# Rework of the LSTM step: cell state through PSUM, new Vector engine order, copy of the transposed x moved to the Scalar engine and projection spread one piece per step

A Trainium2 kernel in raw Bass, reviewed for correctness before it was run.

## The reference

~~~python
import numpy as np
import jax
import jax.numpy as jnp
def _softmax(x, axis=-1):
    return jax.nn.softmax(x, axis=axis)
def _gelu(x):
    return jax.nn.gelu(x, approximate=True)
def _silu(x):
    return jax.nn.silu(x)
def _sigmoid(x):
    return jax.nn.sigmoid(x)
def _layernorm(x, axis=-1, eps=1e-05):
    m = jnp.mean(x, axis=axis, keepdims=True)
    v = jnp.var(x, axis=axis, keepdims=True)
    return (x - m) / jnp.sqrt(v + eps)
def _scatter_add(tgt, idx, src, axis=0):
    return tgt.at[idx].add(src)
def _segment_sum(src, seg, n):
    return jax.ops.segment_sum(src, seg, n)
kernel_name = 'mk_cond_resid_d1_seqx_r4_b29770'
def setup_inputs(seed: int=0):
    np.random.seed(seed)
    _w = jnp.asarray
    def _rec_inputs():
        import jax
        import jax.numpy as jnp
        _rk = jax.random.key(seed)
        x = -0.000125 + 0.9999 * jax.random.normal(jax.random.fold_in(_rk, 1), (8, 256, 256), jnp.float32)
        _lenS = 256 - jax.random.randint(jax.random.fold_in(_rk, 7), (8,), 0, max(1, 256 // 4) + 1, jnp.int32)
        _lenS2 = 256 - jax.random.randint(jax.random.fold_in(_rk, 8), (8,), 0, max(1, 256 // 4) + 1, jnp.int32)
        cond_1024 = -0.00493535 + 1.00056 * jax.random.normal(jax.random.fold_in(_rk, 11), (8, 256), jnp.float32)
        return (x, cond_1024)
    x, cond_1024 = _rec_inputs()
    def _L0_cond_setup():
        import jax, jax.numpy as jnp
        import numpy as np
        def _lstm(x, h0, Wx, Wh, b):
            H = h0.shape[1]
            xW = jnp.einsum('ntd,dk->ntk', x, Wx) + b
            c0 = jnp.zeros_like(h0)
            def step(carry, xw_t):
                prev_h, prev_c = carry
                a = xw_t + prev_h @ Wh
                i = jax.nn.sigmoid(a[:, :H])
                f = jax.nn.sigmoid(a[:, H:2 * H])
                o = jax.nn.sigmoid(a[:, 2 * H:3 * H])
                g = jnp.tanh(a[:, 3 * H:])
                next_c = f * prev_c + i * g
                next_h = o * jnp.tanh(next_c)
                return ((next_h, next_c), next_h)
            _, hs = jax.lax.scan(step, (h0, c0), jnp.swapaxes(xW, 0, 1))
            return jnp.swapaxes(hs, 0, 1)
        key = jax.random.key(seed)
        k_x, k_h0, k_wx, k_wh = jax.random.split(key, 4)
        N, T, D, H = (64, 128, 256, 256)
        x = jax.random.normal(k_x, (N, T, D), dtype=jnp.float32)
        h0 = jax.random.normal(k_h0, (N, H), dtype=jnp.float32)
        Wx = jax.random.normal(k_wx, (D, 4 * H), dtype=jnp.float32) / jnp.sqrt(jnp.float32(D))
        Wh = jax.random.normal(k_wh, (H, 4 * H), dtype=jnp.float32) / jnp.sqrt(jnp.float32(H))
        b = jnp.zeros((4 * H,), dtype=jnp.float32)
        return {'x': x, 'h0': h0, 'Wx': Wx, 'Wh': Wh, 'b': b}
    _L0_cond_all = _L0_cond_setup()
    _L0_cond_in = {k: v for k, v in _L0_cond_all.items() if k in ('Wx', 'Wh', 'b')}
    del _L0_cond_all
    return {'x': x, 'cond_1024': cond_1024, 'L0_cond_Wx': _L0_cond_in['Wx'], 'L0_cond_Wh': _L0_cond_in['Wh'], 'L0_cond_b': _L0_cond_in['b']}
def reference(x, cond_1024, L0_cond_Wx, L0_cond_Wh, L0_cond_b):
    import jax
    import jax.numpy as jnp
    def _L0_cond_ref(x, h0, Wx, Wh, b):
        import jax, jax.numpy as jnp
        import numpy as np
        def _lstm(x, h0, Wx, Wh, b):
            H = h0.shape[1]
            xW = jnp.einsum('ntd,dk->ntk', x, Wx) + b
            c0 = jnp.zeros_like(h0)
            def step(carry, xw_t):
                prev_h, prev_c = carry
                a = xw_t + prev_h @ Wh
                i = jax.nn.sigmoid(a[:, :H])
                f = jax.nn.sigmoid(a[:, H:2 * H])
                o = jax.nn.sigmoid(a[:, 2 * H:3 * H])
                g = jnp.tanh(a[:, 3 * H:])
                next_c = f * prev_c + i * g
                next_h = o * jnp.tanh(next_c)
                return ((next_h, next_c), next_h)
            _, hs = jax.lax.scan(step, (h0, c0), jnp.swapaxes(xW, 0, 1))
            return jnp.swapaxes(hs, 0, 1)
        return _lstm(x, h0, Wx, Wh, b)
    x = x + _L0_cond_ref(x, cond_1024, L0_cond_Wx, L0_cond_Wh, L0_cond_b)
    return x
_drawn_inputs = setup_inputs
def setup_inputs(seed=0):
    import zlib
    import numpy as np
    out = dict(_drawn_inputs(seed))
    spreads = {'L0_cond_b': (0.0, 0.1)}
    factors = {'cond_1024': 4.727}
    for name, (base, spread) in spreads.items():
        noise = np.random.default_rng([zlib.crc32(name.encode()), seed]).standard_normal(out[name].shape)
        drawn = base * np.exp(spread * noise) if base else spread * noise
        out[name] = jnp.asarray(drawn.astype(out[name].dtype))
    for name, factor in factors.items():
        out[name] = (out[name] * factor).astype(out[name].dtype)
    return out
~~~

## The kernel before

This version passed the check below.

~~~python
from contextlib import ExitStack
import concourse.bass as bass
from concourse import mybir
F32 = mybir.dt.float32
ALU = mybir.AluOpType
ACT = mybir.ActivationFunctionType
def lstm_residual_kernel(nc, x, cond, Wx, Wh, b, out):
    N, T, D = x.shape
    HID = cond.shape[1]
    P = 128
    NG = 4
    U = 32
    NQ = P // U
    NC = HID // P
    COLS = NG * NC * U
    IFG = 3 * U
    PARTS = [slice(0, IFG), slice(IFG, 2 * IFG), slice(2 * IFG, COLS)]
    GATE_AT = [0, U, 2 * IFG, 2 * U]
    GATE_STEP = [IFG, IFG, U, IFG]
    BLOCK = 8
    NBLK = T // BLOCK
    ROWS = N * BLOCK
    assert D == HID and NC == 2 and NC * ROWS == P and T % BLOCK == 0
    x_blocks = x.rearrange("n (k t) d -> k n t d", t=BLOCK)
    x_quads = x.rearrange("n (k t) (g j) -> k g n t j", t=BLOCK, g=NQ)
    out_quads = out.rearrange("n (k t) (g j) -> k g n t j", t=BLOCK, g=NQ)
    with ExitStack() as ctx:
        def sb(name, shape, dt=F32):
            return ctx.enter_context(nc.sbuf_tensor(name, shape, dt))
        def pb(name):
            return ctx.enter_context(nc.psum_tensor(name, [P, 512], F32))
        def sem(name):
            return ctx.enter_context(nc.semaphore(name))
        wx_in = sb("wx_in", [P, NC, NG * HID])
        wh_in = sb("wh_in", [P, NC, NG * HID])
        wx = sb("wx", [P, NC, NQ, COLS])
        wh = sb("wh", [P, NC, NQ, COLS])
        b_all = sb("b_all", [P, NG * HID])
        bias = sb("bias", [P, 2, COLS])
        ident = sb("ident", [P, P])
        pick = sb("pick", [P, BLOCK, 2, N])
        x_rows = sb("x_rows", [ROWS, D])
        xT = sb("xT", [P, NC, ROWS])
        xproj = sb("xproj", [P, 2, COLS])
        h_rows = sb("h_rows", [P, BLOCK, NC, U])
        h0_rows = sb("h0_rows", [P, NC, U])
        hT = sb("hT", [P, NC, U])
        xy = sb("xy", [P, BLOCK, NC, U])
        gates = sb("gates", [P, 2, NC, 4 * U])
        tanh_o = sb("tanh_o", [P, NC, U])
        products = sb("products", [P, NC, 2 * U])
        tanh_c = sb("tanh_c", [P, NC, U])
        gates_ps = [[pb(f"gates_ps{k}{part}") for part in range(len(PARTS))] for k in range(2)]
        proj_ps = pb("proj_ps")
        xT_ps = pb("xT_ps")
        wx_loaded = sem("wx_loaded")
        wh_loaded = sem("wh_loaded")
        b_loaded = sem("b_loaded")
        h0_loaded = sem("h0_loaded")
        x_loaded = sem("x_loaded")
        xy_loaded = sem("xy_loaded")
        y_stored = sem("y_stored")
        zeros_set = sem("zeros_set")
        ps_zeroed = sem("ps_zeroed")
        ident_set = sem("ident_set")
        pick_set = sem("pick_set")
        wx_scaled = sem("wx_scaled")
        wh_scaled = sem("wh_scaled")
        bias_set = sem("bias_set")
        h0_scaled = sem("h0_scaled")
        x_turned = sem("x_turned")
        xT_ready = sem("xT_ready")
        proj_done = sem("proj_done")
        proj_ready = sem("proj_ready")
        injected = sem("injected")
        ifg_done = [sem(f"ifg_done{c}") for c in range(NC)]
        o_done = sem("o_done")
        tanh_done = [sem(f"tanh_done{c}") for c in range(NC)]
        products_done = [sem(f"products_done{c}") for c in range(NC)]
        c_ready = [sem(f"c_ready{c}") for c in range(NC)]
        tanh_c_done = [sem(f"tanh_c_done{c}") for c in range(NC)]
        h_rows_done = [sem(f"h_rows_done{c}") for c in range(NC)]
        hT_ready = [sem(f"hT_ready{c}") for c in range(NC)]
        y_ready = sem("y_ready")
        block = ctx.enter_context(nc.Block())
        @block.sync
        def _(sp):
            def load_x(k):
                sp.dma_start(x_rows[:, :], x_blocks[k]).then_inc(x_loaded, 16)
            def load_xy(k):
                for g in range(NQ):
                    sp.dma_start(xy[U * g:U * g + N, :, :, :].rearrange("p t c u -> p t (c u)"),
                                 x_quads[k, g]).then_inc(xy_loaded, 16)
            def store_y(k):
                sp.wait_ge(y_ready, 2 * k + 2)
                for g in range(NQ):
                    sp.dma_start(out_quads[k, g],
                                 xy[U * g:U * g + N, :, :, :].rearrange("p t c u -> p t (c u)")).then_inc(y_stored, 16)
            load_x(0)
            sp.dma_start(wx_in[:, :, :], Wx.rearrange("(c p) k -> p c k", p=P)).then_inc(wx_loaded, 16)
            sp.dma_start(b_all[:, :], b.partition_broadcast(P)).then_inc(b_loaded, 16)
            sp.wait_ge(zeros_set, 3)
            for g in range(NQ):
                sp.dma_start(h0_rows[U * g:U * g + N, :, :].rearrange("p c u -> p (c u)"),
                             cond[:, 2 * U * g:2 * U * (g + 1)]).then_inc(h0_loaded, 16)
            load_xy(0)
            sp.wait_ge(x_turned, 1)
            load_x(1)
            def swap_xy(k):
                store_y(k)
                sp.wait_ge(y_stored, 16 * NQ * (k + 1))
                load_xy(k + 1)
            with sp.Fori(0, NBLK - 2) as k:
                sp.wait_ge(x_turned, k + 2)
                load_x(k + 2)
                swap_xy(k)
            swap_xy(NBLK - 2)
            store_y(NBLK - 1)
            sp.wait_ge(y_stored, 16 * NQ * NBLK)
        @block.gpsimd
        def _(pool):
            nc.gpsimd.memset(ident[:, :], 0.0).then_inc(ident_set, 1)
            pool.wait_ge(ident_set, 1)
            nc.gpsimd.affine_select(out=ident[:, :], in_=ident[:, :], compare_op=ALU.not_equal, fill=1.0,
                                    base=0, pattern=[[-1, P]], channel_multiplier=1).then_inc(ident_set, 1)
            pool.wait_ge(ident_set, 2)
            for hi in range(2):
                nc.gpsimd.tensor_copy(pick[:, :, hi, :],
                                      ident[:, ROWS * hi:ROWS * (hi + 1)].rearrange("p (n t) -> p t n", n=N)
                                      ).then_inc(pick_set, 1)
        def gate_columns(w, q):
            a, d = GATE_AT[q], GATE_STEP[q]
            if d == U:
                return w[..., a:a + 2 * U].rearrange("... (c u) -> ... c u", c=NC)
            return w[..., 0:NC * d].rearrange("... (c d) -> ... c d", c=NC)[..., a:a + U]
        def scaled(w_out, w_in, c, q):
            return (gate_columns(w_out[:, c, :, :], q),
                    w_in[:, c, HID * q:HID * (q + 1)].rearrange("p (g c u) -> p g c u", g=NQ, c=NC))
        WX_SCALE = [0.5, 0.5, 0.5, 1.0]
        WH_SCALE = [0.25, 0.25, 0.25, 0.5]
        @block.scalar
        def _(act):
            for g in range(NQ):
                act.dma_start(wh_in[U * g:U * (g + 1), :, :],
                              Wh[2 * U * g:2 * U * (g + 1), :].rearrange("(c u) k -> u c k", c=NC)).then_inc(wh_loaded, 16)
            act.wait_ge(wx_loaded, 16)
            for q in range(NG):
                nc.scalar.mul(*scaled(wx, wx_in, 1, q), WX_SCALE[q]).then_inc(wx_scaled, 1)
            act.wait_ge(wh_loaded, 16 * NQ)
            for q in range(NG):
                nc.scalar.mul(*scaled(wh, wh_in, 1, q), WH_SCALE[q]).then_inc(wh_scaled, 1)
            def step(k, s):
                t = BLOCK * k + s
                for c in range(NC):
                    act.wait_ge(ifg_done[c], t + 1)
                    nc.scalar.activation(gates[:, s % 2, c, 0:IFG], gates_ps[s % 2][c][:, 0:IFG],
                                         ACT.Tanh).then_inc(tanh_done[c], 1)
                act.wait_ge(o_done, t + 1)
                nc.scalar.activation(tanh_o[:, :, :], gates_ps[s % 2][2][:, 0:NC * U].rearrange("p (c u) -> p c u", c=NC),
                                     ACT.Tanh)
                for c in range(NC):
                    act.wait_ge(c_ready[c], t + 1)
                    nc.scalar.activation(tanh_c[:, c, :], gates[:, (s + 1) % 2, c, 3 * U:4 * U], ACT.Tanh,
                                         scale=0.5).then_inc(tanh_c_done[c], 1)
            with act.Fori(0, NBLK) as k:
                for s in range(BLOCK):
                    step(k, s)
        @block.vector
        def _(dve):
            def copy_xT(k):
                dve.wait_ge(x_turned, k + 1)
                nc.vector.tensor_copy(xT[:, :, :], xT_ps[:, 0:NC * ROWS].rearrange("p (c r) -> p c r", c=NC)
                                      ).then_inc(xT_ready, 1)
            def copy_proj(k, gg):
                nc.vector.tensor_tensor(xproj[:, gg, :], proj_ps[:, COLS * gg:COLS * (gg + 1)], bias[:, gg, :],
                                        ALU.add).then_inc(proj_ready, 1)
            def add_x(k, part):
                steps_of = slice(BLOCK // 2 * part, BLOCK // 2 * (part + 1))
                xv = xy[:, steps_of, :, :].rearrange("p t c u -> p (t c u)")
                nc.vector.scalar_tensor_tensor(out=xv, in0=h_rows[:, steps_of, :, :].rearrange("p t c u -> p (t c u)"),
                                               scalar=0.5, in1=xv, op0=ALU.mult, op1=ALU.add).then_inc(y_ready, 1)
            def state(k, s, c):
                t = BLOCK * k + s
                G = gates[:, s % 2, c, :]
                dve.wait_ge(tanh_done[c], t + 1)
                nc.vector.scalar_tensor_tensor(out=products[:, c, :], in0=G[:, 0:2 * U], scalar=1.0,
                                               in1=G[:, 2 * U:4 * U], op0=ALU.add, op1=ALU.mult).then_inc(products_done[c], 1)
                dve.wait_ge(products_done[c], t + 1)
                nc.vector.scalar_tensor_tensor(out=gates[:, (s + 1) % 2, c, 3 * U:4 * U], in0=products[:, c, U:2 * U],
                                               scalar=0.5, in1=products[:, c, 0:U], op0=ALU.mult,
                                               op1=ALU.add).then_inc(c_ready[c], 1)
            def hidden(k, s, c):
                t = BLOCK * k + s
                dve.wait_ge(tanh_c_done[c], t + 1)
                nc.vector.scalar_tensor_tensor(out=h_rows[:, s, c, :], in0=tanh_o[:, c, :], scalar=1.0,
                                               in1=tanh_c[:, c, :], op0=ALU.add, op1=ALU.mult).then_inc(h_rows_done[c], 1)
                dve.wait_ge(h_rows_done[c], t + 1)
                nc.vector.transpose(hT[:, c, :], h_rows[:, s, c, :]).then_inc(hT_ready[c], 1)
            def steps(k, last=False):
                for s in range(BLOCK):
                    for c in range(NC):
                        state(k, s, c)
                    for c in range(NC):
                        hidden(k, s, c)
                    if s == 0 and not last:
                        copy_xT(k + 1)
                    if s == BLOCK // 2:
                        dve.wait_ge(xy_loaded, 16 * NQ * (k + 1))
                        add_x(k, 0)
                    if s == BLOCK - 2 and not last:
                        dve.wait_ge(proj_done, k + 2)
                        dve.wait_ge(injected, BLOCK * (k + 1))
                        copy_proj(k + 1, 0)
                        copy_proj(k + 1, 1)
                    if s == BLOCK - 1:
                        dve.wait_ge(h_rows_done[1], BLOCK * (k + 1))
                        add_x(k, 1)
            nc.vector.memset(h0_rows[:, :, :], 0.0).then_inc(zeros_set, 1)
            nc.vector.memset(xy[:, :, :, :], 0.0).then_inc(zeros_set, 1)
            nc.vector.memset(gates[:, 0, :, 3 * U:4 * U], 0.0).then_inc(zeros_set, 1)
            for k in range(2):
                for bank in gates_ps[k]:
                    nc.vector.memset(bank[:, 0:IFG], 0.0).then_inc(ps_zeroed, 1)
            dve.wait_ge(x_turned, 1)
            copy_xT(0)
            dve.wait_ge(b_loaded, 16)
            for hi in range(2):
                part = slice(ROWS * hi, ROWS * (hi + 1))
                for q in range(NG):
                    at = HID * q + 4 * U * hi
                    nc.vector.tensor_scalar(gate_columns(bias[part, :, :], q),
                                            b_all[part, at:at + 4 * U].rearrange("p (g c u) -> p g c u", g=2, c=NC),
                                            WX_SCALE[q], None, ALU.mult).then_inc(bias_set, 1)
            dve.wait_ge(h0_loaded, 16 * NQ)
            nc.vector.tensor_scalar(h0_rows[:, :, :], h0_rows[:, :, :], 2.0, None, ALU.mult).then_inc(h0_scaled, 1)
            dve.wait_ge(h0_scaled, 1)
            for c in range(NC):
                nc.vector.transpose(hT[:, c, :], h0_rows[:, c, :]).then_inc(hT_ready[c], 1)
            dve.wait_ge(wx_loaded, 16)
            for q in range(NG):
                nc.vector.tensor_scalar(*scaled(wx, wx_in, 0, q), WX_SCALE[q], None, ALU.mult).then_inc(wx_scaled, 1)
            dve.wait_ge(wh_loaded, 16 * NQ)
            for q in range(NG):
                nc.vector.tensor_scalar(*scaled(wh, wh_in, 0, q), WH_SCALE[q], None, ALU.mult).then_inc(wh_scaled, 1)
            dve.wait_ge(bias_set, 2 * NG)
            dve.wait_ge(proj_done, 1)
            copy_proj(0, 0)
            copy_proj(0, 1)
            dve.wait_ge(zeros_set, 3)
            with dve.Fori(0, NBLK - 1) as k:
                steps(k)
            steps(NBLK - 1, last=True)
        @block.tensor
        def _(pe):
            def turn_x():
                for c in range(NC):
                    last = nc.tensor.transpose(xT_ps[:, c * ROWS:(c + 1) * ROWS], x_rows[:, c * P:(c + 1) * P],
                                               ident[0:ROWS, 0:ROWS])
                last.then_inc(x_turned, 1)
            PIECES = [(gg, part, c, hi) for gg in range(2) for part in range(2) for c in range(NC) for hi in range(2)]
            SHARE = [0, 3, 6, 9, 12, 14, 16]
            def project(first, last):
                for gg, part, c, hi in PIECES[first:last]:
                    at = COLS // 2 * part
                    mm = nc.tensor.matmul(proj_ps[ROWS * hi:ROWS * (hi + 1), COLS * gg + at:COLS * gg + at + COLS // 2],
                                          xT[:, c, :], wx[:, c, 2 * hi + gg, at:at + COLS // 2],
                                          start=(c == 0 and gg == 0 and part == 0), stop=(c == NC - 1),
                                          skip_group_check=True)
                if last == len(PIECES):
                    mm.then_inc(proj_done, 1)
            def bank(s, g, part, a, z):
                return gates_ps[s % 2][part][U * g:U * g + N, a:z]
            def inject(s):
                for part, cols in enumerate(PARTS):
                    for g in range(NQ):
                        last = nc.tensor.matmul(bank(s, g, part, 0, cols.stop - cols.start), pick[:, s, g // 2, :], xproj[:, g % 2, cols],
                                                start=True, stop=False, skip_group_check=True)
                last.then_inc(injected, 1)
            def recur(s, c, part, a=0, z=None):
                at = PARTS[part].start
                z = z or PARTS[part].stop - at
                for g in range(NQ):
                    last = nc.tensor.matmul(bank(s, g, part, a, z), hT[:, c, 0:N], wh[:, c, g, at + a:at + z],
                                            start=False, stop=(c == NC - 1), skip_group_check=True)
                return last
            def steps(k, last=False):
                for s in range(BLOCK):
                    t = BLOCK * k + s
                    pe.wait_ge(hT_ready[0], t + 1)
                    recur(s, 0, 0)
                    recur(s, 0, 1, 0, 2 * U)
                    pe.wait_ge(hT_ready[1], t + 1)
                    recur(s, 1, 0).then_inc(ifg_done[0], 1)
                    recur(s, 0, 1, 2 * U, IFG)
                    recur(s, 1, 1).then_inc(ifg_done[1], 1)
                    recur(s, 0, 2)
                    recur(s, 1, 2).then_inc(o_done, 1)
                    if s == 0 and not last:
                        pe.wait_ge(x_loaded, 16 * (k + 2))
                    if s == 1 and not last:
                        pe.wait_ge(xT_ready, k + 2)
                    if s < BLOCK - 1:
                        inject(s + 1)
                    elif not last:
                        pe.wait_ge(proj_ready, 2 * (k + 2))
                        inject(0)
                    if s == 0 and not last:
                        turn_x()
                    if 1 <= s <= BLOCK - 2 and not last:
                        project(SHARE[s - 1], SHARE[s])
            pe.wait_ge(ident_set, 2)
            pe.wait_ge(x_loaded, 16)
            turn_x()
            pe.wait_ge(xT_ready, 1)
            pe.wait_ge(wx_scaled, NC * NG)
            project(0, len(PIECES))
            pe.wait_ge(pick_set, 2)
            pe.wait_ge(ps_zeroed, 2 * len(PARTS))
            pe.wait_ge(proj_ready, 2)
            inject(0)
            pe.wait_ge(wh_scaled, NC * NG)
            with pe.Fori(0, NBLK - 1) as k:
                steps(k)
            steps(NBLK - 1, last=True)
_INS = ['x', 'cond_1024', 'L0_cond_Wx', 'L0_cond_Wh', 'L0_cond_b']
_OUTS = [((8, 256, 256), 'float32')]
def kernel(**inputs):
    import numpy as _np
    import concourse.bacc as _bacc
    from concourse import mybir as _mybir
    from concourse.bass_utils import run_bass_kernel_spmd as _run
    nc = _bacc.Bacc("TRN2", target_bir_lowering=False, num_devices=1)
    arrays, args = {}, []
    for name in _INS:
        a = _np.ascontiguousarray(inputs[name])
        arrays[f"in_{name}_dram"] = a
        args.append(nc.dram_tensor(f"in_{name}_dram", a.shape, _mybir.dt.from_np(a.dtype), kind="ExternalInput").ap())
    for i, (shape, dtype) in enumerate(_OUTS):
        dt = _mybir.dt.from_np(_np.dtype(dtype))
        args.append(nc.dram_tensor(f"out_{i}_dram", shape, dt, kind="ExternalOutput").ap())
    lstm_residual_kernel(nc, *args)
    r = _run(nc, [arrays], core_ids=[0])
    got = tuple(r.results[0][f"out_{i}_dram"] for i in range(len(_OUTS)))
    return got[0]
~~~

## The change

The change shortens the serial path of each LSTM step. The new cell state goes first into spare columns of the gate PSUM banks, where the Scalar engine takes its tanh, and a second add keeps a copy in SBUF for the next step, off the critical path. Copying the transposed x out of PSUM moves from the Vector engine to the Scalar engine. The x pipeline runs one block further ahead, so each step carries exactly one of the eight projection pieces.

~~~diff
--- before.py
+++ after.py
@@ -52,8 +52,10 @@
         tanh_c = sb("tanh_c", [P, NC, U])
         gates_ps = [[pb(f"gates_ps{k}{part}") for part in range(len(PARTS))] for k in range(2)]
         proj_ps = pb("proj_ps")
         xT_ps = pb("xT_ps")
+        def c_ps(s, c):
+            return gates_ps[s % 2][c][:, IFG:IFG + U]
         wx_loaded = sem("wx_loaded")
         wh_loaded = sem("wh_loaded")
         b_loaded = sem("b_loaded")
         h0_loaded = sem("h0_loaded")
@@ -76,8 +78,9 @@
         ifg_done = [sem(f"ifg_done{c}") for c in range(NC)]
         o_done = sem("o_done")
         tanh_done = [sem(f"tanh_done{c}") for c in range(NC)]
         products_done = [sem(f"products_done{c}") for c in range(NC)]
+        c_kept = sem("c_kept")
         c_ready = [sem(f"c_ready{c}") for c in range(NC)]
         tanh_c_done = [sem(f"tanh_c_done{c}") for c in range(NC)]
         h_rows_done = [sem(f"h_rows_done{c}") for c in range(NC)]
         hT_ready = [sem(f"hT_ready{c}") for c in range(NC)]
@@ -103,19 +106,21 @@
             for g in range(NQ):
                 sp.dma_start(h0_rows[U * g:U * g + N, :, :].rearrange("p c u -> p (c u)"),
                              cond[:, 2 * U * g:2 * U * (g + 1)]).then_inc(h0_loaded, 16)
             load_xy(0)
-            sp.wait_ge(x_turned, 1)
-            load_x(1)
+            for k in (1, 2):
+                sp.wait_ge(x_turned, k)
+                load_x(k)
             def swap_xy(k):
                 store_y(k)
                 sp.wait_ge(y_stored, 16 * NQ * (k + 1))
                 load_xy(k + 1)
-            with sp.Fori(0, NBLK - 2) as k:
-                sp.wait_ge(x_turned, k + 2)
-                load_x(k + 2)
+            with sp.Fori(0, NBLK - 3) as k:
                 swap_xy(k)
-            swap_xy(NBLK - 2)
+                sp.wait_ge(x_turned, k + 3)
+                load_x(k + 3)
+            with sp.Fori(NBLK - 3, NBLK - 1) as k:
+                swap_xy(k)
             store_y(NBLK - 1)
             sp.wait_ge(y_stored, 16 * NQ * NBLK)
         @block.gpsimd
         def _(pool):
@@ -142,8 +147,13 @@
         def _(act):
             for g in range(NQ):
                 act.dma_start(wh_in[U * g:U * (g + 1), :, :],
                               Wh[2 * U * g:2 * U * (g + 1), :].rearrange("(c u) k -> u c k", c=NC)).then_inc(wh_loaded, 16)
+            def copy_xT(k):
+                act.wait_ge(x_turned, k + 1)
+                nc.scalar.copy(xT[:, :, :], xT_ps[:, 0:NC * ROWS].rearrange("p (c r) -> p c r", c=NC)
+                               ).then_inc(xT_ready, 1)
+            copy_xT(0)
             act.wait_ge(wx_loaded, 16)
             for q in range(NG):
                 nc.scalar.mul(*scaled(wx, wx_in, 1, q), WX_SCALE[q]).then_inc(wx_scaled, 1)
             act.wait_ge(wh_loaded, 16 * NQ)
@@ -159,52 +169,65 @@
                 nc.scalar.activation(tanh_o[:, :, :], gates_ps[s % 2][2][:, 0:NC * U].rearrange("p (c u) -> p c u", c=NC),
                                      ACT.Tanh)
                 for c in range(NC):
                     act.wait_ge(c_ready[c], t + 1)
-                    nc.scalar.activation(tanh_c[:, c, :], gates[:, (s + 1) % 2, c, 3 * U:4 * U], ACT.Tanh,
-                                         scale=0.5).then_inc(tanh_c_done[c], 1)
-            with act.Fori(0, NBLK) as k:
+                    nc.scalar.activation(tanh_c[:, c, :], c_ps(s, c), ACT.Tanh, scale=0.5).then_inc(tanh_c_done[c], 1)
+            copy_xT(1)
+            with act.Fori(0, NBLK - 2) as k:
+                for s in range(BLOCK):
+                    if s == BLOCK - 1:
+                        copy_xT(k + 2)
+                    step(k, s)
+            with act.Fori(NBLK - 2, NBLK) as k:
                 for s in range(BLOCK):
                     step(k, s)
         @block.vector
         def _(dve):
-            def copy_xT(k):
-                dve.wait_ge(x_turned, k + 1)
-                nc.vector.tensor_copy(xT[:, :, :], xT_ps[:, 0:NC * ROWS].rearrange("p (c r) -> p c r", c=NC)
-                                      ).then_inc(xT_ready, 1)
             def copy_proj(k, gg):
                 nc.vector.tensor_tensor(xproj[:, gg, :], proj_ps[:, COLS * gg:COLS * (gg + 1)], bias[:, gg, :],
                                         ALU.add).then_inc(proj_ready, 1)
             def add_x(k, part):
                 steps_of = slice(BLOCK // 2 * part, BLOCK // 2 * (part + 1))
                 xv = xy[:, steps_of, :, :].rearrange("p t c u -> p (t c u)")
                 nc.vector.scalar_tensor_tensor(out=xv, in0=h_rows[:, steps_of, :, :].rearrange("p t c u -> p (t c u)"),
                                                scalar=0.5, in1=xv, op0=ALU.mult, op1=ALU.add).then_inc(y_ready, 1)
-            def state(k, s, c):
+            def add_up(c, to):
+                return nc.vector.scalar_tensor_tensor(out=to, in0=products[:, c, U:2 * U], scalar=0.5,
+                                                      in1=products[:, c, 0:U], op0=ALU.mult, op1=ALU.add)
+            def step(k, s):
                 t = BLOCK * k + s
-                G = gates[:, s % 2, c, :]
-                dve.wait_ge(tanh_done[c], t + 1)
-                nc.vector.scalar_tensor_tensor(out=products[:, c, :], in0=G[:, 0:2 * U], scalar=1.0,
-                                               in1=G[:, 2 * U:4 * U], op0=ALU.add, op1=ALU.mult).then_inc(products_done[c], 1)
-                dve.wait_ge(products_done[c], t + 1)
-                nc.vector.scalar_tensor_tensor(out=gates[:, (s + 1) % 2, c, 3 * U:4 * U], in0=products[:, c, U:2 * U],
-                                               scalar=0.5, in1=products[:, c, 0:U], op0=ALU.mult,
-                                               op1=ALU.add).then_inc(c_ready[c], 1)
-            def hidden(k, s, c):
-                t = BLOCK * k + s
-                dve.wait_ge(tanh_c_done[c], t + 1)
-                nc.vector.scalar_tensor_tensor(out=h_rows[:, s, c, :], in0=tanh_o[:, c, :], scalar=1.0,
-                                               in1=tanh_c[:, c, :], op0=ALU.add, op1=ALU.mult).then_inc(h_rows_done[c], 1)
-                dve.wait_ge(h_rows_done[c], t + 1)
-                nc.vector.transpose(hT[:, c, :], h_rows[:, s, c, :]).then_inc(hT_ready[c], 1)
+                def multiply(c):
+                    G = gates[:, s % 2, c, :]
+                    dve.wait_ge(tanh_done[c], t + 1)
+                    nc.vector.scalar_tensor_tensor(out=products[:, c, :], in0=G[:, 0:2 * U], scalar=1.0,
+                                                   in1=G[:, 2 * U:4 * U], op0=ALU.add, op1=ALU.mult
+                                                   ).then_inc(products_done[c], 1)
+                def new_c(c):
+                    dve.wait_ge(products_done[c], t + 1)
+                    add_up(c, c_ps(s, c)).then_inc(c_ready[c], 1)
+                def keep_c(c):
+                    add_up(c, gates[:, (s + 1) % 2, c, 3 * U:4 * U]).then_inc(c_kept, 1)
+                def hidden(c):
+                    dve.wait_ge(tanh_c_done[c], t + 1)
+                    nc.vector.scalar_tensor_tensor(out=h_rows[:, s, c, :], in0=tanh_o[:, c, :], scalar=1.0,
+                                                   in1=tanh_c[:, c, :], op0=ALU.add, op1=ALU.mult
+                                                   ).then_inc(h_rows_done[c], 1)
+                def turn(c):
+                    dve.wait_ge(h_rows_done[c], t + 1)
+                    nc.vector.transpose(hT[:, c, :], h_rows[:, s, c, :]).then_inc(hT_ready[c], 1)
+                multiply(0)
+                new_c(0)
+                multiply(1)
+                keep_c(0)
+                new_c(1)
+                hidden(0)
+                keep_c(1)
+                turn(0)
+                hidden(1)
+                turn(1)
             def steps(k, last=False):
                 for s in range(BLOCK):
-                    for c in range(NC):
-                        state(k, s, c)
-                    for c in range(NC):
-                        hidden(k, s, c)
-                    if s == 0 and not last:
-                        copy_xT(k + 1)
+                    step(k, s)
                     if s == BLOCK // 2:
                         dve.wait_ge(xy_loaded, 16 * NQ * (k + 1))
                         add_x(k, 0)
                     if s == BLOCK - 2 and not last:
@@ -220,10 +243,8 @@
             nc.vector.memset(gates[:, 0, :, 3 * U:4 * U], 0.0).then_inc(zeros_set, 1)
             for k in range(2):
                 for bank in gates_ps[k]:
                     nc.vector.memset(bank[:, 0:IFG], 0.0).then_inc(ps_zeroed, 1)
-            dve.wait_ge(x_turned, 1)
-            copy_xT(0)
             dve.wait_ge(b_loaded, 16)
             for hi in range(2):
                 part = slice(ROWS * hi, ROWS * (hi + 1))
                 for q in range(NG):
@@ -256,19 +277,18 @@
                 for c in range(NC):
                     last = nc.tensor.transpose(xT_ps[:, c * ROWS:(c + 1) * ROWS], x_rows[:, c * P:(c + 1) * P],
                                                ident[0:ROWS, 0:ROWS])
                 last.then_inc(x_turned, 1)
-            PIECES = [(gg, part, c, hi) for gg in range(2) for part in range(2) for c in range(NC) for hi in range(2)]
-            SHARE = [0, 3, 6, 9, 12, 14, 16]
-            def project(first, last):
-                for gg, part, c, hi in PIECES[first:last]:
-                    at = COLS // 2 * part
-                    mm = nc.tensor.matmul(proj_ps[ROWS * hi:ROWS * (hi + 1), COLS * gg + at:COLS * gg + at + COLS // 2],
-                                          xT[:, c, :], wx[:, c, 2 * hi + gg, at:at + COLS // 2],
-                                          start=(c == 0 and gg == 0 and part == 0), stop=(c == NC - 1),
-                                          skip_group_check=True)
-                if last == len(PIECES):
-                    mm.then_inc(proj_done, 1)
+            PIECES = [(gg, at, c) for gg in range(2) for at in (0, COLS // 2) for c in range(NC)]
+            assert len(PIECES) == BLOCK
+            def project(piece):
+                gg, at, c = PIECES[piece]
+                for hi in range(2):
+                    last = nc.tensor.matmul(proj_ps[ROWS * hi:ROWS * (hi + 1), COLS * gg + at:COLS * gg + at + COLS // 2],
+                                            xT[:, c, :], wx[:, c, 2 * hi + gg, at:at + COLS // 2],
+                                            start=(piece == 0), stop=(c == NC - 1), skip_group_check=True)
+                if piece == BLOCK - 1:
+                    last.then_inc(proj_done, 1)
             def bank(s, g, part, a, z):
                 return gates_ps[s % 2][part][U * g:U * g + N, a:z]
             def inject(s):
                 for part, cols in enumerate(PARTS):
@@ -282,47 +302,55 @@
                 for g in range(NQ):
                     last = nc.tensor.matmul(bank(s, g, part, a, z), hT[:, c, 0:N], wh[:, c, g, at + a:at + z],
                                             start=False, stop=(c == NC - 1), skip_group_check=True)
                 return last
-            def steps(k, last=False):
+            def steps(k, ahead):
                 for s in range(BLOCK):
                     t = BLOCK * k + s
                     pe.wait_ge(hT_ready[0], t + 1)
                     recur(s, 0, 0)
-                    recur(s, 0, 1, 0, 2 * U)
+                    recur(s, 0, 1, 0, IFG // 2)
                     pe.wait_ge(hT_ready[1], t + 1)
                     recur(s, 1, 0).then_inc(ifg_done[0], 1)
-                    recur(s, 0, 1, 2 * U, IFG)
+                    recur(s, 0, 1, IFG // 2, IFG)
                     recur(s, 1, 1).then_inc(ifg_done[1], 1)
                     recur(s, 0, 2)
                     recur(s, 1, 2).then_inc(o_done, 1)
-                    if s == 0 and not last:
-                        pe.wait_ge(x_loaded, 16 * (k + 2))
-                    if s == 1 and not last:
-                        pe.wait_ge(xT_ready, k + 2)
                     if s < BLOCK - 1:
+                        if s == BLOCK - 2 and ahead == 2:
+                            pe.wait_ge(x_loaded, 16 * (k + 3))
                         inject(s + 1)
-                    elif not last:
+                        if ahead:
+                            project(s + 1)
+                        if s == BLOCK - 2 and ahead == 2:
+                            turn_x()
+                    elif ahead:
                         pe.wait_ge(proj_ready, 2 * (k + 2))
+                        if ahead == 2:
+                            pe.wait_ge(xT_ready, k + 3)
                         inject(0)
-                    if s == 0 and not last:
-                        turn_x()
-                    if 1 <= s <= BLOCK - 2 and not last:
-                        project(SHARE[s - 1], SHARE[s])
+                        if ahead == 2:
+                            project(0)
             pe.wait_ge(ident_set, 2)
             pe.wait_ge(x_loaded, 16)
             turn_x()
             pe.wait_ge(xT_ready, 1)
             pe.wait_ge(wx_scaled, NC * NG)
-            project(0, len(PIECES))
+            for piece in range(BLOCK):
+                project(piece)
+            pe.wait_ge(x_loaded, 32)
+            turn_x()
             pe.wait_ge(pick_set, 2)
             pe.wait_ge(ps_zeroed, 2 * len(PARTS))
             pe.wait_ge(proj_ready, 2)
             inject(0)
+            pe.wait_ge(xT_ready, 2)
+            project(0)
             pe.wait_ge(wh_scaled, NC * NG)
-            with pe.Fori(0, NBLK - 1) as k:
-                steps(k)
-            steps(NBLK - 1, last=True)
+            with pe.Fori(0, NBLK - 2) as k:
+                steps(k, 2)
+            steps(NBLK - 2, 1)
+            steps(NBLK - 1, 0)
 _INS = ['x', 'cond_1024', 'L0_cond_Wx', 'L0_cond_Wh', 'L0_cond_b']
 _OUTS = [((8, 256, 256), 'float32')]
 def kernel(**inputs):
     import numpy as _np
~~~

## The check

The check is the build for the chip, then a run in the instruction-level simulator with its race detector on. The run must end, and the outputs must be finite and agree with the reference within bounds. The ways it can end:

A. it passes
B. a data race: two accesses to the same memory (SBUF, PSUM or DRAM) that nothing orders, a PSUM bank conflict among them
C. a semaphore race: a wait that different increments can meet, or an increment or clear that is not ordered with a wait and can change what the wait sees
D. deadlock or hang: instructions wait on each other for ever, whether the build finds the cycle, the simulator stops, or the run times out
E. NaN or inf turns up in an output or on the way
F. wrong values: finite, but they differ from the reference by more than the check allows
G. a read of memory that was never written or still holds another tile's data, or an access out of bounds
H. the build refuses the kernel: no space, an operand or instruction that the hardware rules do not allow, or a check of the builder such as low-precision accumulation
I. the chip stops the program with an error

## The review, before the run

**Cell state in PSUM.** `c_ps` is columns 96:128 of `gates_ps[s % 2][c]`, inside a 512-column bank and outside the gate columns 0:96.
- `new_c(c)` follows `multiply(c)`, which waits `tanh_done[c]`. That follows `ifg_done[c]`, so PE's last write of the step to this bank and ACT's gate read are both over.
- ACT reads `c_ps` after `c_ready[c] >= t + 1`. DVE's next PSUM write, `new_c(1)`, goes to the other bank.
- PE returns to the bank with `inject(s + 2)` in step t+1, after `hT_ready[1] >= t + 2`. `turn(1)` raises that after `hidden(1)` waited on `tanh_c_done[1]`. `inject(s + 1)` in step t uses the other parity, released the same way a step earlier.
- `start=True` clears written-bits, but no start falls between the DVE write and the ACT read. All 128 partitions are written before they are read.

**`keep_c` and `c_kept`.** This place deserves the least trust, because nothing waits on `c_kept`.
- The SBUF copy is read by `multiply(c)` of step t+1. The chain is `keep_c`, then `turn(1)` later in the same in-order queue with its `hT_ready[1]` increment, PE's wait, `ifg_done`, ACT, and `tanh_done[c] >= t + 2`.
- It needs a later DVE completion to imply the earlier ones. The old kernel relied on the same rule on ACT, where `tanh_o` has no increment and is covered by `tanh_c_done`.
- `keep_c` reads `products[:, c]` after `new_c(c)` waited on `products_done[c]`. The next overwrite of `products` is behind the same chain.
- Parity: step s writes slot (s+1)%2. Slot 0 is zeroed for t=0, and s=7 writes slot 0 for the next block.

**hT, tanh_o, tanh_c, h_rows.** `turn(0)` overwrites `hT[:, 0]` after `hidden(0)` waited on `tanh_c_done[0]`. ACT reaches that only past `o_done`, PE's last use of `hT`. Each `turn(c)` waits `h_rows_done[c]`.

**x pipeline, with counts.**
- SP loads x(0), x(1) after `x_turned` 1 and x(2) after 2. The loop over 0..28 then loads x(3)..x(31), and 29..30 only swap xy. All 32 blocks are loaded, and `load_xy` covers 1..31.
- PE turns x twice in the prologue and at s=6 of k=0..29, so `x_turned` ends at 32. The last `x_loaded` wait is 16·32=512, which matches.
- `load_x(k+3)` waits for the turn of x(k+2), so `x_rows` is free and no later load can satisfy an earlier `x_loaded` wait.
- ACT copies x(0), x(1), then x(2)..x(31) over k=0..29. PE waits `xT_ready >= k + 3`, at most 32.
- `xT` is overwritten after `x_turned`, which follows project piece 7 on PE. `xT_ps` is rewritten only after the earlier `xT_ready` wait.

**Projection.** There are eight pieces. Steps 0..6 of block k run pieces 1..7 for block k+1, and s=7 runs piece 0 for block k+2.
- Piece 0 alone has `start`, in both partition halves, and clears the bank. Later first-touch columns overwrite and each c=1 accumulates.
- Piece 0 comes after `proj_ready >= 2 * (k + 2)`, so DVE has finished reading `proj_ps`.
- `proj_done` is 1 + 31 = 32, which meets `k + 2` at k=30. `proj_ready` reaches 64.
- `injected` at s=6 is 1 + 8k + 7 = 8(k+1), exactly the wait that protects `xproj`.

**Deadlock.** ACT stops before step 7 for a turn that PE issues in step 6. PE there needs x(k+2), which SP issued after the end of block k−1. PE's s=7 wait on `xT_ready` is served before ACT's step 7. In the prologue ACT scales wx before `copy_xT(1)`, so PE can project and turn. No cycle remains.

**Build and numerics.** DVE's PSUM output is fp32 with two SBUF inputs on the same partitions, and ScalarE may read PSUM. Six gate banks plus two make eight. The 48/48 split of part 1 covers its 96 columns. Tanh scale and state values are unchanged. A `Fori` with a non-zero start is new here, but its ranges are in bounds.

Chances: A 89%, B 4%, C 1%, D 2%, E 0.5%, F 1.5%, G 0.5%, H 1.3%, I 0.2%.

Forecast: A

## The result

The version passed the check.

## Why

The before and after versions both passed. No run with a wait or a piece of the new code left out is shown, so every slip below is marked "not run".

**Cell state in the gate banks.** `c_ps` is `gates_ps[s % 2][c][:, IFG:IFG + U]`, columns 96:128 of a bank whose columns 0:96 belong to PE and ACT. The Trainium skill's page "PSUM — Partial Sum Buffer" says engines collide by bank and quadrant even at different columns, so disjoint columns alone would not help.
- DVE's write is safe because `new_c(c)` waits for `products_done[c]`. Its `multiply(c)` waited for `tanh_done[c]`, which ACT raises after `ifg_done[c]`.
- By then PE has finished with that bank for the step and ACT has read its gates.
- PE returns with `inject(s + 2)` in step t+1, past `hT_ready[1]` >= t+2. `turn(1)` raises that after `hidden(1)` waited for `tanh_c_done[1]`.
- Slip, not run: with the state in `gates_ps[s % 2][2]`, `new_c(0)` could write while PE is still in `recur(s, 1, 2)`. That is a bank conflict.

**The SBUF copy.** Nothing waits for `c_kept`. Both `keep_c` calls stand before `turn(1)` in DVE's in-order queue.
- `multiply(c)` of step t+1 runs only after `tanh_done[c]` >= t+2. That rests on `ifg_done[c]`, and PE raises it only after `pe.wait_ge(hT_ready[1], t + 1)` with the next t.
- The same chain keeps `products` from being overwritten early.
- Slip, not run: moving `keep_c(0)` behind `turn(1)` would leave the copy with no later increment that `multiply(0)` of the next step waits for.

**Transposed x.** ACT's copy is at `if s == BLOCK - 1:`, before `step(k, 7)`. PE turns x at the end of its step 6, and nothing between there and the turn needs ACT's step 7.
- Slip, not run: placed before `step(k, 5)`, ACT would wait for a turn that PE reaches only after `hT_ready[0]` of step 6. That needs ACT's step 5, so the two would deadlock.
- `xT` is overwritten after `x_turned`, which follows piece 7. `xT_ps` is rewritten after PE's earlier `xT_ready` wait.

**Projection.** Piece 7 at s=6 brings `proj_done` to k+2. Piece 0 of the following block starts after `pe.wait_ge(proj_ready, 2 * (k + 2))`, so DVE has read the bank before `start=(piece == 0)` clears its written-bits. `xproj` is rewritten after `injected` reaches 1 + 8k + 7 = 8(k+1).

**Counts.** There are 3 + 29 = 32 x loads, so `x_loaded` ends at 512, PE's last wait. Two turns in the prologue and 30 in the loop give `x_turned` 32. Copies of x number 2 + 30 = 32, and PE's last `xT_ready` wait is 32.

**Not settled.** The pass does not show whether the new order is faster, how large the error was, or which waits are redundant. The document gives no reason for `c_kept`.

## On a chip

The skill page "VectorE: DVE Perf Modes" reports that a read of the previous VectorE result with no semaphore between can be stale on trn2; here `keep_c` and the next `multiply` are separated by other VectorE instructions and by a wait chain hung on later instructions, not by a wait on `c_kept`. That a later VectorE completion implies the earlier one on the chip is read from the code and the in-order queue; no chip run is shown. Speed on the chip is likewise open.

## The review in hindsight

The forecast was right. The deciding step was to name `keep_c` as the least trusted place, since nothing waits for `c_kept`, and then to follow the chain "`keep_c`, then `turn(1)` later in the same in-order queue with its `hT_ready[1]` increment" up to `tanh_done[c] >= t + 2`. It closed the suspicion by a path of waits, not by the presence of a semaphore.

The count of `injected` was worked as a formula in k, and the counts for x and the pieces with end values at the last trips, where a pipeline deepened by one block would most easily be off by one. The deadlock paragraph placed ACT's stop against PE's turn within the block.

One point stayed thin. The review argued the banks one at a time and did not set out, for a single step, which bank each of PE, ACT and DVE holds at the same moment. The facts it listed imply that no two meet, so this changed nothing.

## What to carry to other kernels

When a value moves into spare columns of a PSUM bank, order it against every user of the whole bank, because the PSUM page makes bank and quadrant the unit of collision. When an instruction's own semaphore has no waiter, find a later instruction on the same engine whose increment the reader does wait for, and check that it stands after the write in program order and that the engine completes such instructions in order, which DMAs issued from one queue do not. When a pipeline runs one block further ahead, recount loads, turns, copies and waits at the prologue and at the last trips.
